# A change to a kernel

A Trainium2 kernel in raw Bass. Each change is traced through the code before it is run; then its result is given, and at the end why.

## The inputs

From the reference program:

~~~python
kernel_name = 'mk_adj_preln_d4_adj_128_38d3dd'
~~~

The reference program's inputs, by name, type and shape:

~~~text
x: float32 [64, 256, 128]
adj: float32 [256, 256]
L0_gnn_b_lin: float32 [256]
L0_gnn_a: float32 [256]
L1_gnn_Wi: float32 [128, 128]
L1_gnn_bi: float32 [128]
L1_gnn_We: float32 [256, 1]
L1_gnn_be: float32 [1]
L1_gnn_Wn: float32 [256, 128]
L1_gnn_bn: float32 [128]
L1_gnn_Wm: float32 [256, 128]
L1_gnn_bm: float32 [128]
L2_gnn_q: float32 [128, 128]
L2_gnn_k: float32 [128, 128]
L2_gnn_v: float32 [128, 128]
L3_gnn_w3_w: float32 [128, 256]
L3_gnn_w3_b: float32 [128]
L3_gnn_u3_w: float32 [128, 128]
L3_gnn_u3_b: float32 [128]
L3_gnn_w4_w: float32 [128, 256]
L3_gnn_w4_b: float32 [128]
L3_gnn_w5_w: float32 [128, 256]
L3_gnn_w5_b: float32 [128]
L3_gnn_u5_w: float32 [128, 128]
L3_gnn_u5_b: float32 [128]
~~~

## The kernel

This version passes the check below. Parts that the changes do not touch are left out, as marked.

~~~python
from contextlib import ExitStack
import concourse.bass as bass
from concourse import mybir
F32 = mybir.dt.float32
ALU = mybir.AluOpType
ACT = mybir.ActivationFunctionType
AXIS = mybir.AxisListType
P = 128
N = 256
NB = N // P
E = 256
EC = E // P
NEG_SLOPE0 = 0.2
# ... lines 14 to 17 left out
GROUPS = 4
ROWS = P // GROUPS
LOTS_B = EC * ROWS
LOTS = 2 * LOTS_B
BLOCKS = GROUPS * NB
RING = 8
ROUNDS = LOTS // RING
LEAD = 3
POST = dict(score=5, exp=6, transpose=10, copy=11, aggregate=12, tanh=14, residual=15)
PRE = dict(stats=40, norm=43, transpose=46, copy=49, project=57, evacuate=61)
# ... lines 28 to 31 left out
LN3 = dict(stats=2, norm=5, transpose=9, copy=10)
L3_AT, L3_PERIOD = 12, 22
L3 = dict(message=0, copy=2, gates=4, reset=7, update=9, candidate=10, z_gate=12, tanh=13, state=15, transpose=18, back=20)
# ... lines 35 to 45 stand in the diff
    for half in (0, LOTS_B):
        put(vector, POST, half, score=7, transpose=1.5, residual=3.4)
# ... lines 48 to 56 stand in the diff
    put(scalar, L2, 0, copy=9.6, tanh=9.6, exp=9.5)
# ... lines 58 to 74 stand in the diff
        for at in (POST["score"], POST["transpose"], PRE["stats"]):
            spare[half + at] += 1
    for at in (LN1["stats"], LN2["stats"], LN3["stats"], L1["elu"], L1["recv_elu"], L2["residual"]):
        spare[at] += 1
    for s in range(STEPS):
# ... lines 80 to 85 stand in the diff
    PAIRS = BATCHES // 2
    x_rows = x.rearrange("b (r p) d -> b p r d", p=P)
    out_rows = out.rearrange("b (r p) d -> b p r d", p=P)
# ... lines 89 to 96 left out
        def at(self, per_turn, more):
            if self.it is None:
                return per_turn * self.m + more
            return self.it * per_turn + (2 * per_turn + more)
    def need(eng, sem, value):
        if isinstance(value, int) and value <= 0:
            return
        eng.wait_ge(sem, value)
# ... lines 105 to 111 left out
    with ExitStack() as ctx:
        def sb(name, shape):
            return ctx.enter_context(nc.sbuf_tensor(name, shape, F32))
        def bank(name):
            return ctx.enter_context(nc.psum_tensor(name, [P, 512], F32))
        def sem(name):
            return ctx.enter_context(nc.semaphore(name))
        ident = sb("ident", [P, P])
# ... lines 120 to 123 left out
        A = sb("A", [P, NB, N])
        AT = sb("AT", [P, NB, N])
        a_col = sb("a_col", [P, EC])
        a_lin = sb("a_lin", [P, EC])
# ... lines 128 to 135 stand in the diff
        Wi = sb("Wi", [P, P])
        We = sb("We", [P, 2])
        be = sb("be", [P, 1])
        We_tgt_wide = sb("We_tgt_wide", [P, P])
        Wn = sb("Wn", [P, 2, P])
        Wm = sb("Wm", [P, 2, P])
        bm_half = sb("bm_half", [1, P])
        cols = sb("cols", [P, 7])
        bias3 = sb("bias3", [P, 3])
        raw2 = sb("raw2", [P, 2, P])
        Wv = sb("Wv", [P, P])
# ... lines 147 to 151 left out
        qT, kT, u3T, u5T_half = (turned[:, n, :] for n in range(4))
        X0 = sb("X0", [P, 2, NB, P])
# ... lines 154 to 160 stand in the diff
        mv0 = sb("mv0", [P, NB, 2])
        var0 = sb("var0", [P, NB])
# ... lines 163 to 187 left out
        h1T = sb("h1T", [P, 2 * N])
        exp1 = sb("exp1", [P, 2 * N])
        xhT = sb("xhT", [P, 2 * N])
        xh = sb("xh", [P, 4, P])
        src_bias = sb("src_bias", [P, 4])
        edge = sb("edge", [P, 2, NB, N])
        aggT = sb("aggT", [P, 2 * N])
        selfT = sb("selfT", [P, 2 * N])
        exp1r = sb("exp1r", [P, 2 * N])
        recvT = sb("recvT", [P, 2 * N])
        h2T = sb("h2T", [P, 2 * N])
        YT = sb("YT", [P, 2 * N])
        HV = sb("HV", [P, 4, P + 1])
# ... lines 201 to 208 left out
        rh = sb("rh", [P, 2 * N])
        cand = sb("cand", [P, 2 * N])
# ... lines 211 to 217 stand in the diff
        gp_const, dve_const, pe_const = sem("gp_const"), sem("dve_const"), sem("pe_const")
# ... lines 219 to 228 stand in the diff
        ln_stats = [sem(f"ln{n}_stats") for n in (1, 2, 3)]
        ln_mv = [sem(f"ln{n}_mv") for n in (1, 2, 3)]
        ln_eps = [sem(f"ln{n}_eps") for n in (1, 2, 3)]
        ln_rstd = [sem(f"ln{n}_rstd") for n in (1, 2, 3)]
        ln_shift = [sem(f"ln{n}_shift") for n in (1, 2, 3)]
        h_ready = [sem(f"h{n}_ready") for n in (1, 2, 3)]
        hT_psum = [sem(f"h{n}T_psum") for n in (1, 2, 3)]
        hT_ready = [sem(f"h{n}T_ready") for n in (1, 2, 3)]
        xh_psum, xh_exp, xh_min, xhT_ready = (sem(n) for n in "xh_psum xh_exp xh_min xhT_ready".split())
        edge_psum, src_ready, xh_ready, edge_tanh, edge_ready = (sem(n) for n in "edge_psum src_ready xh_ready edge_tanh edge_ready".split())
        agg1_psum, aggT_ready, selfT_ready = (sem(n) for n in "agg1_psum aggT_ready selfT_ready".split())
        recv_psum, recv_exp, recv_min, recvT_ready = (sem(n) for n in "recv_psum recv_exp recv_min recvT_ready".split())
        out1_psum, x2_ready = sem("out1_psum"), sem("x2_ready")
        y_psum, yT_ready, hv_ready, logit_psum, tanh2_ready = (sem(n) for n in "y_psum yT_ready hv_ready logit_psum tanh2_ready".split())
        exp2_ready, weight2_ready, agg2_psum, inv2_ready, x3_ready = (sem(n) for n in "exp2_ready weight2_ready agg2_psum inv2_ready x3_ready".split())
        x3_held = sem("x3_held")
        m_psum, mT_ready, r_psum, tr_ready, rh_ready, z_psum, tz_ready = (sem(n) for n in "m_psum mT_ready r_psum tr_ready rh_ready z_psum tz_ready".split())
        cand_psum, cand_ready, diff_ready, gated_ready = (sem(n) for n in "cand_psum cand_ready diff_ready gated_ready".split())
        state_ready, state_psum, state_back = (sem(n) for n in "state_ready state_psum state_back".split())
        out_ready, out_stored = sem("out_ready"), sem("out_stored")
# ... lines 249 to 258 left out
        def _(sp):
            def load(dst, src, done=loaded_rest):
                sp.dma_start(dst, src, allow_slow_non_contiguous=True).then_inc(done, 16)
            sp.sem_inc(out_stored, 16)
# ... lines 263 to 303 left out
        def _(gp):
            gp.memset(ident[:], 0.0).then_inc(gp_const, 1)
# ... lines 306 to 311 stand in the diff
                gp.tensor_tensor(minus_mean_, mean, minus_one[:, 0:width], ALU.mult)
                gp.tensor_tensor(eps_var, var_, eps[:, 0:width], ALU.add).then_inc(sem_eps, 1)
                gp.wait_ge(sem_eps, value)
                gp.tensor_tensor(rstd_, eps_var, minus_half[:, 0:width], ALU.pow).then_inc(sem_rstd, 1)
                gp.wait_ge(sem_rstd, value)
                gp.tensor_tensor(shift_, minus_mean_, rstd_, ALU.mult).then_inc(sem_shift, 1)
            def pre(value):
                norm_factors(mv0[:, :, 0], mv0[:, :, 1], var0[:], rstd0[:], minus_mean0[:], shift0[:], NB,
                             pre_mv, pre_eps, pre_rstd, pre_shift, value)
# ... lines 321 to 330 stand in the diff
                        if t == ln["stats"] and runs:
                            norm(n, turn)
            run_turns(gp, body)
        @block.vector
        def _(dve):
            def constant(ins, step, done=dve_const):
                ins.then_inc(done, 1)
                dve.wait_ge(done, step)
            def setup_layer0():
                constant(dve.memset(a_window[:], 0.0), 2)
                dve.wait_ge(loaded, 16 * LOADS0)
                dve.tensor_scalar(a_window[:, :, ROWS - 1:ROWS], a_col[:].unsqueeze(2), 1.0 - NEG_SLOPE0, None, ALU.mult)
# ... lines 343 to 353 stand in the diff
                    dve.memset(ones[:], 1.0)
                    dve.memset(HV[:, :, P:P + 1], 1.0)
                    dve.tensor_copy(We_tgt_wide[:], We[:, 1:2].to_broadcast([P, P]))
# ... lines 357 to 363 left out
                if t == SETUP_REST["vector_turned"]:
                    dve.wait_ge(pe_rest_const, 1)
                    dve.tensor_copy(turned[:, 0:3], R1[:, 0:3 * P].rearrange("p (n k) -> p n k", n=3))
                    dve.tensor_scalar(turned[:, 3], R1[:, 3 * P:4 * P], 0.5, None, ALU.mult)
                    constant(dve.tensor_copy(W345[:], R0[:, 0:3 * P].rearrange("p (n k) -> p n k", n=3)), 5, dve_rest_const)
                    constant(dve.tensor_tensor(W345[:, 0], W345[:, 0], W345[:, 1], ALU.subtract), DVE_REST_TURNED, dve_rest_const)
# ... lines 370 to 422 stand in the diff
                                                        lin_i[:, y, r:r + 1], ALU.subtract, ALU.add)
                    last.then_inc(exp_bias_ready, 1)
# ... lines 425 to 431 stand in the diff
                    dve.wait_ge(tanh0_ready, value)
                    dve.scalar_tensor_tensor(X1[:, NB * y:NB * y + NB], tanh0[:], 0.5, X0[:, y], ALU.mult,
                                             ALU.add).then_inc(x1_ready, 1)
            def stats(t, ln, n, src, pair):
                if t == ln["stats"]:
# ... lines 437 to 443 stand in the diff
                        last = dve.bn_aggr(mv[:, n, r], st[:, n, r])
                    last.then_inc(ln_mv[n], 1)
# ... lines 446 to 452 stand in the diff
                pair = turn.at(1, 0)
                if t == LN1["stats"]:
# ... lines 455 to 461 stand in the diff
                if t == L1["mask"]:
                    dve.wait_ge(edge_tanh, pair)
                    for y in range(2):
                        last = dve.scalar_tensor_tensor(edge[:, y], edge[:, y], 1.0, maskT[:], ALU.add, ALU.mult)
                    last.then_inc(edge_ready, 1)
                if t == L1["agg_copy"]:
# ... lines 468 to 474 stand in the diff
                                      ALU.add).then_inc(x2_ready, 1)
            def layer2(t, turn):
# ... lines 477 to 480 left out
                if t == L2["mask"]:
                    dve.wait_ge(exp2_ready, pair)
                    dve.tensor_tensor(weight2[:], weight2[:], AT[:].unsqueeze(1).to_broadcast([P, 2, NB, N]),
# ... lines 484 to 497 stand in the diff
            def layer3(t, turn):
                pair = turn.at(1, -1)
                if t == LN3["stats"]:
# ... lines 501 to 505 left out
                for cols_, blocks_, _, gates, step, _ in layer3_parts(turn, s):
                    if p == L3["update"]:
                        dve.wait_ge(tr_ready, step)
                        dve.scalar_tensor_tensor(rh[:, cols_], tr[:, cols_], 1.0, h3T[:, cols_], ALU.add, ALU.mult).then_inc(rh_ready, 1)
# ... lines 510 to 521 stand in the diff
                    if p == L3["back"] and s == STEPS - 1:
                        dve.wait_ge(state_psum, step)
                        dve.wait_ge(out_stored, turn.at(32, -48))
                        dve.tensor_tensor(OUT[:, blocks_], rows(gates[:, cols_]), X3_held[:, blocks_], ALU.add).then_inc(out_ready, 1)
# ... lines 526 to 550 left out
        def _(act):
            def blocks(turn, t):
                y, p = divmod(t, LOTS_B)
                row, c = divmod(p, EC)
                place, rnd = t % RING, t // RING
# ... lines 556 to 566 stand in the diff
                    act.wait_ge(pre_shift, value)
                    for r in range(NB):
                        last = act.activation(H0[:, y, r], X0[:, y, r], ACT.Relu, bias=shift0[:, r:r + 1], scale=rstd0[:, r:r + 1])
                    last.then_inc(h0_ready, 1)
                if p == PRE["copy"]:
# ... lines 572 to 582 stand in the diff
                    for r in range(NB):
                        last = act.activation(prob[:, r], S[y][:, r * N:(r + 1) * N], ACT.Exp, bias=exp_bias[:, r:r + 1],
                                              accum_out=row_sum[:, r:r + 1])
                    last.then_inc(prob_ready, 1)
                if p == POST["copy"]:
                    act.wait_ge(probT_psum, value)
                    act.activation(probT[:], PB[:].rearrange("p (r i) -> p r i", r=NB), ACT.Copy).then_inc(probT_ready, 1)
                if p == POST["tanh"]:
                    act.wait_ge(attn_psum, value)
                    act.wait_ge(half_inv_ready, value)
# ... lines 593 to 601 left out
            def layer1(t, turn):
                pair = turn.at(1, 0)
                norm(t, LN1, 0, X1, h1, pair)
                if t == LN1["copy"]:
                    act.wait_ge(hT_psum[0], pair)
# ... lines 607 to 616 stand in the diff
                        for r in range(NB):
                            n = NB * y + r
                            last = act.activation(edge[:, y, r], S[1][:, y * N:(y + 1) * N], ACT.Tanh,
                                                  bias=src_bias[:, n:n + 1], scale=0.5)
# ... lines 621 to 643 stand in the diff
                if t == L2["exp"]:
                    act.wait_ge(tanh2_ready, pair)
                    act.activation(weight2[:], logit2[:], ACT.Exp, scale=LOGIT_BOUND2).then_inc(exp2_ready, 1)
            def layer3(t, turn):
                pair = turn.at(1, -1)
                norm(t, LN3, 2, X3_held, h3, pair)
                if t == LN3["copy"]:
                    act.wait_ge(hT_psum[2], pair)
                    act.activation(h3T[:], R0[:], ACT.Copy).then_inc(hT_ready[2], 1)
# ... lines 653 to 655 left out
                for cols_, blocks_, messages, gates, step, _ in layer3_parts(turn, s):
                    if p == L3["copy"]:
                        act.wait_ge(m_psum, step)
                        act.activation(mT[:, cols_], messages[:, cols_], ACT.Copy).then_inc(mT_ready, 1)
                    if p == L3["reset"]:
                        act.wait_ge(r_psum, step)
                        act.activation(tr[:, cols_], gates[:, cols_], ACT.Tanh, bias=bias3[:, 1:2], scale=0.5).then_inc(tr_ready, 1)
                    if p == L3["z_gate"]:
                        act.wait_ge(z_psum, step)
                        act.activation(tz[:, cols_], gates[:, cols_], ACT.Tanh, bias=bias3[:, 0:1], scale=0.5).then_inc(tz_ready, 1)
                    if p == L3["tanh"]:
                        act.wait_ge(cand_psum, step)
                        act.activation(cand[:, cols_], messages[:, cols_], ACT.Tanh, bias=bias3[:, 2:3]).then_inc(cand_ready, 1)
                    if p == L3["back"] and s < STEPS - 1:
                        act.wait_ge(state_psum, step)
                        act.activation(h3[:, blocks_], rows(gates[:, cols_]), ACT.Copy).then_inc(state_back, 1)
# ... lines 672 to 692 left out
        def _(pe):
            def mm(dst, lhsT, rhs, start=True, stop=True):
                return pe.matmul(dst, lhsT, rhs, start=start, stop=stop)
            def setup_layer0():
                pe.wait_ge(gp_const, 2)
                pe.wait_ge(loaded, 16 * LOADS0)
                for j in range(NB):
                    for i in range(NB):
# ... lines 701 to 711 stand in the diff
                    pe.wait_ge(loaded_rest, 16 * LOADS_REST)
                    for n, w in enumerate((raw2[:, 0], raw2[:, 1], rawu[:, 0], rawu[:, 1])):
                        pe.transpose(R1[:, n * P:(n + 1) * P], w, ident[:])
# ... lines 715 to 718 left out
                if t == SETUP_REST["product"]:
                    pe.wait_ge(dve_rest_const, DVE_REST_TURNED)
                    mm(R0[:, 0:P], qT, kT).then_inc(pe_rest_const, 1)
                if t == SETUP_REST["ready"]:
                    pe.wait_ge(dve_rest_const, DVE_REST_ALL)
            def lot(turn, t):
                y, p = divmod(t, LOTS_B)
                row, c = divmod(p, EC)
                place, rnd = t % RING, t // RING
                if p == 0:
                    need(pe, prob_ready, turn.at(2, y - 1))
                    if y == 0:
                        need(pe, x3_ready, turn.at(1, -1))
# ... lines 732 to 744 stand in the diff
                last.then_inc(freed[place], 1)
            def pre(p, y, value, bank_read=None):
                if p == PRE["transpose"]:
                    pe.wait_ge(h0_ready, value)
# ... lines 749 to 751 left out
                if p == PRE["project"]:
                    pe.wait_ge(h0T_ready, value)
                    if bank_read is not None:
# ... lines 755 to 764 stand in the diff
                    for j in range(NB):
                        for i in range(NB):
                            last = pe.transpose(PB[:, j * N + i * P:j * N + (i + 1) * P], prob[:, i, j * P:(j + 1) * P], ident[:])
                    last.then_inc(probT_psum, 1)
                if p == POST["aggregate"]:
                    pe.wait_ge(probT_ready, value)
# ... lines 771 to 774 left out
            def turn_blocks(n, bank_):
                for r in range(4):
                    last = pe.transpose(bank_[:, r * P:(r + 1) * P], (h1, h2, h3)[n][:, r], ident[:])
                last.then_inc(hT_psum[n], 1)
            def layer1(t, turn):
                pair = turn.at(1, 0)
                if t == LN1["transpose"]:
                    pe.wait_ge(h_ready[0], pair)
# ... lines 783 to 812 stand in the diff
                        mm(S[1][:, n * P:(n + 1) * P], ones[0:1, :], bm_half[:], True, False)
                        mm(S[1][:, n * P:(n + 1) * P], recvT[:, n * P:(n + 1) * P], Wm[:, 0], False, False)
                        last = mm(S[1][:, n * P:(n + 1) * P], xhT[:, n * P:(n + 1) * P], Wm[:, 1], False, True)
                    last.then_inc(out1_psum, 1)
            def layer2(t, turn):
# ... lines 818 to 842 stand in the diff
                                          HV[:, NB * y + r], r == 0, r == NB - 1)
                    last.then_inc(agg2_psum, 1)
            def layer3(t, turn):
# ... lines 846 to 852 left out
                for cols_, blocks_, messages, gates, step, back in layer3_parts(turn, s):
                    if p == L3["message"]:
                        if s == 0:
                            pe.wait_ge(hT_ready[2], pair)
# ... lines 857 to 862 left out
                    if p == L3["gates"]:
                        pe.wait_ge(mT_ready, step)
                        mm(gates[:, cols_], W345[:, 1], mT[:, cols_], True, False)
                        mm(gates[:, cols_], u3T, h3T[:, cols_], False, True).then_inc(r_psum, 1)
                        mm(messages[:, cols_], W345[:, 2], mT[:, cols_], True, False)
                    if p == L3["candidate"]:
                        pe.wait_ge(tr_ready, step)
                        pe.matmul(gates[:, cols_], W345[:, 0], mT[:, cols_], start=False, stop=True,
                                  skip_group_check=True).then_inc(z_psum, 1)
                        pe.wait_ge(rh_ready, step)
                        mm(messages[:, cols_], u5T_half, rh[:, cols_], False, True).then_inc(cand_psum, 1)
# ... lines 874 to 881 left out
            pe.wait_ge(dve_const, DVE_CONST_ALL)
# ... lines 883 to 907 left out
def kernel(**inputs):
# ... lines 909 to 913 left out
    for name in _INS:
        a = np.ascontiguousarray(inputs[name])
        arrays[f"in_{name}"] = a
        args.append(nc.dram_tensor(f"in_{name}", a.shape, mybir.dt.from_np(a.dtype), kind="ExternalInput").ap())
# ... lines 918 to 921 left out
~~~

## The check

Each version is built for the chip and then run in the instruction-level simulator with its race detector on. The run must end, and the outputs must be finite and agree with the reference within bounds. A version can fail by a data race, a semaphore race, a deadlock, NaN or inf, wrong values, a read of memory that it has not written, or a refusal by the build. The simulator fills memory that was never written with NaN and refuses most reads of bytes that still belong to an earlier tile.

## Change 1, to the kernel above

~~~diff
--- before.py
+++ after.py
@@ -35,11 +35,12 @@
 SRC_COLS = slice(2 * N - 4, 2 * N)
 LOADS0, LOADS_REST = 3, 21
 SETUP_REST = dict(vector_raw=12, transpose=14, vector_turned=20, product=24, vector_product=30, ready=34)
-DVE_CONST_A_LIN, DVE_CONST_ALL = 4, 7
+DVE_CONST_A_LIN, DVE_CONST_ALL = 4, 9
 DVE_REST_TURNED, DVE_REST_ALL = 6, 7
-VECTOR_BLOCK, SCALAR_BLOCK = 2.63, 3.62
+VECTOR_BLOCK, VECTOR_START, SCALAR_BLOCK, POOL_BLOCK = 2.67, 0.69, 3.57, 4.5
+LARGEST = 3.4028234e38
 def stage_costs():
-    vector, scalar = [0.0] * LOTS, [0.0] * LOTS
+    vector, scalar, pool = [0.0] * LOTS, [0.0] * LOTS, [0.0] * LOTS
     def put(costs, table, at, **stages):
         for name, cost in stages.items():
             costs[at + table[name]] += cost
@@ -48,9 +49,11 @@
         put(scalar, POST, half, exp=10, copy=4.8, tanh=5)
         put(vector, PRE, half, stats=5.5, evacuate=0.6)
         put(scalar, PRE, half, norm=5, copy=2.6, evacuate=12)
+        put(pool, PRE, half, stats=20)
     for ln in (LN1, LN2, LN3):
         put(vector, ln, 0, stats=11)
         put(scalar, ln, 0, norm=10, copy=4.8)
+        put(pool, ln, 0, stats=20)
     put(vector, L1, 0, elu=10, edge_copy=1.3, mask=12, agg_copy=6, recv_elu=10, residual=6)
     put(scalar, L1, 0, exp=5.7, edge_copy=4.8, tanh=14.2, agg_copy=4.8, recv_exp=5.7)
     put(vector, L2, 0, mask=11.4, residual=11.8)
@@ -58,17 +61,21 @@
     for s in range(STEPS):
         put(vector, L3, L3_AT + s * L3_PERIOD, update=6, state=18)
         put(scalar, L3, L3_AT + s * L3_PERIOD, copy=4.8, reset=5.7, z_gate=5.7, tanh=5.7, back=4.8 if s < STEPS - 1 else 0)
-    return vector, scalar
+    return vector, scalar, pool
 def share_blocks():
-    vector, scalar = stage_costs()
-    shares, v, s = [], 0.0, 0.0
+    vector, scalar, pool = stage_costs()
+    shares, v, s, q = [], 0.0, 0.0, 0.0
     for t in range(LOTS):
-        n = min(range(1, BLOCKS), key=lambda n: max(v + (BLOCKS - n) * VECTOR_BLOCK, s + n * SCALAR_BLOCK))
-        shares.append(n)
-        v += (BLOCKS - n) * VECTOR_BLOCK + vector[t]
-        s += n * SCALAR_BLOCK + scalar[t]
+        def ends(share):
+            d, g, a = share
+            return sorted((v + VECTOR_START * (1 + d % 2) + d * VECTOR_BLOCK, q + g * POOL_BLOCK, s + a * SCALAR_BLOCK), reverse=True)
+        d, g, a = min(((d, BLOCKS - d - a, a) for d in range(1, BLOCKS) for a in range(1, BLOCKS - d)), key=ends)
+        shares.append((d, g, a))
+        v += VECTOR_START * (1 + d % 2) + d * VECTOR_BLOCK + vector[t]
+        q += g * POOL_BLOCK + pool[t]
+        s += a * SCALAR_BLOCK + scalar[t]
     return shares
-ACT_BLOCKS = share_blocks()
+SHARES = share_blocks()
 def spare_blocks():
     spare = [0] * LOTS
     for half in (0, LOTS_B):
@@ -80,6 +87,29 @@
         spare[L3_AT + s * L3_PERIOD + L3["state"]] += 2
     return spare
 SPARE_BLOCKS = spare_blocks()
+def vector_pieces(t):
+    left, held = SHARES[t][0], []
+    for _ in range(SPARE_BLOCKS[t]):
+        if left >= 2:
+            size = 2 if left >= 4 and left % 2 == 0 else 1
+            held.insert(0, (left - size, left))
+            left -= size
+    first = [(0, left - left % 2)] if left > 1 else []
+    if left % 2:
+        first.append((left - 1, left))
+    return first + held, len(first)
+PIECES = [vector_pieces(t) for t in range(LOTS)]
+def group_half(n):
+    return divmod(n, NB)
+def node(t, n):
+    row = t % LOTS_B // EC
+    g, half = group_half(n)
+    return half * P + g * ROWS + row
+def scalar_runs(y, c, n):
+    mine = [n >= BLOCKS - SHARES[y * LOTS_B + row * EC + c][2] for row in range(ROWS)]
+    edges = [row for row in range(ROWS) if mine[row] and (row == 0 or not mine[row - 1])]
+    ends = [row + 1 for row in range(ROWS) if mine[row] and (row == ROWS - 1 or not mine[row + 1])]
+    return list(zip(edges, ends))
 def gnn_stack(nc, x, adj, L0_b, L0_a, L1_Wi, L1_bi, L1_We, L1_be, L1_Wn, L1_bn, L1_Wm, L1_bm, L2_q, L2_k, L2_v,
               L3_w3_w, L3_w3_b, L3_u3_w, L3_u3_b, L3_w4_w, L3_w4_b, L3_w5_w, L3_w5_b, L3_u5_w, L3_u5_b, out):
     BATCHES = x.shape[0]
@@ -128,8 +158,12 @@
         a_lin_wide = sb("a_lin_wide", [P, EC, P])
         a_window = sb("a_window", [P, EC, 2 * ROWS - 1])
         b0_col = sb("b0_col", [P, EC])
-        w_lin = sb("w_lin", [P, 3])
-        w2_lin_wide = sb("w2_lin_wide", [P, P])
+        AT_minus = sb("AT_minus", [P, N])
+        w_lin = sb("w_lin", [P, 4])
+        w_lin4 = sb("w_lin4", [P, 4])
+        w2_lin = sb("w2_lin", [P, 1])
+        by_max = sb("by_max", [P, EC, 2, NB, P])
+        lin_w = sb("lin_w", [P, 2, NB, P])
         A_bias = sb("A_bias", [P, NB, N])
         maskT = sb("maskT", [P, NB, N])
         maskT_tmp = sb("maskT_tmp", [P, NB, N])
@@ -154,7 +188,7 @@
         H0 = sb("H0", [P, 2, NB, P])
         H0T = sb("H0T", [P, 2, N])
         U = sb("U", [P, 2, EC, N])
-        V = sb("V", [P, 2, EC, N])
+        W = sb("W", [P, 2, EC, N])
         lin_i = sb("lin_i", [P, 2, NB])
         ring = sb("ring", [P, RING, GROUPS, NB * N])
         st0 = sb("st0", [P, NB, 6])
@@ -211,7 +245,7 @@
         diff = sb("diff", [P, 2 * N])
         gated = sb("gated", [P, 2 * N])
         S = [bank("S0"), bank("S1")]
-        V_bank = [bank("V0"), bank("V1")]
+        W_bank = [bank("W0"), bank("W1")]
         PA, PB = bank("PA"), bank("PB")
         R0, R1 = bank("R0"), bank("R1")
         loaded = sem("loaded")
@@ -219,10 +253,12 @@
         loaded_rest, dve_rest_const, pe_rest_const = sem("loaded_rest"), sem("dve_rest_const"), sem("pe_rest_const")
         by_dve = [sem(f"by_dve{n}") for n in range(RING)]
         by_act = [sem(f"by_act{n}") for n in range(RING)]
+        by_pool = [sem(f"by_pool{n}") for n in range(RING)]
+        mask_ones, mask_set = sem("mask_ones"), sem("mask_set")
         freed = [sem(f"freed{n}") for n in range(RING)]
         x_loaded, pre_stats, pre_mv, pre_eps, pre_rstd = (sem(n) for n in "x_loaded pre_stats pre_mv pre_eps pre_rstd".split())
         pre_shift, h0_ready, h0T_psum, h0T_ready = (sem(n) for n in "pre_shift h0_ready h0T_psum h0T_ready".split())
-        uv_psum, u_ready, v_ready = (sem(n) for n in "uv_psum u_ready v_ready".split())
+        uw_psum, u_ready, w_ready = (sem(n) for n in "uw_psum u_ready w_ready".split())
         max_ready, exp_bias_ready, prob_ready = (sem(n) for n in "max_ready exp_bias_ready prob_ready".split())
         probT_psum, probT_ready, inv_ready, half_inv_ready = (sem(n) for n in "probT_psum probT_ready inv_ready half_inv_ready".split())
         attn_psum, tanh0_ready, x1_ready = (sem(n) for n in "attn_psum tanh0_ready x1_ready".split())
@@ -306,6 +342,15 @@
             gp.wait_ge(gp_const, 1)
             gp.affine_select(out=ident[:], in_=ident[:], compare_op=ALU.not_equal, fill=1.0, base=0,
                              pattern=[[-1, P]], channel_multiplier=1).then_inc(gp_const, 1)
+            gp.memset(by_max[:], 1.0).then_inc(mask_ones, 1)
+            gp.wait_ge(mask_ones, 1)
+            for y in range(2):
+                for c in range(EC):
+                    for n in range(BLOCKS):
+                        g, half = group_half(n)
+                        for first, end in scalar_runs(y, c, n):
+                            gp.memset(by_max[:, c, y, half, g * ROWS + first:g * ROWS + end], 0.0)
+            gp.sem_inc(mask_set, 1)
             gp.wait_ge(dve_const, 1)
             def norm_factors(mean, var_, eps_var, rstd_, minus_mean_, shift_, width, sem_in, sem_eps, sem_rstd, sem_shift, value):
                 gp.wait_ge(sem_in, value)
@@ -321,10 +366,27 @@
             def norm(n, turn):
                 norm_factors(mv[:, n, :, 0], mv[:, n, :, 1], var[:, n], rstd[:, n], minus_mean[:, n], shift[:, n], 4,
                              ln_mv[n], ln_eps[n], ln_rstd[n], ln_shift[n], turn.at(1, -(n // 2)))
+            def blocks(turn, t):
+                y, p = divmod(t, LOTS_B)
+                row, c = divmod(p, EC)
+                place, rnd = t % RING, t // RING
+                d, count, _ = SHARES[t]
+                need(gp, freed[place], turn.at(ROUNDS, rnd))
+                if p == 0:
+                    gp.wait_ge(u_ready, turn.at(2, y + 1))
+                    gp.wait_ge(w_ready, turn.at(2, y + 1))
+                for n in range(d, d + count):
+                    g, half = group_half(n)
+                    i = node(t, n)
+                    last = gp.tensor_scalar(ring[:, place, g, half * N:(half + 1) * N], W[:, y, c], LARGEST,
+                                            U[:, y, c, i:i + 1], ALU.min, ALU.max)
+                last.then_inc(by_pool[place], 1)
             pre(1)
             def body(turn):
                 for t in range(LOTS):
                     y, p = divmod(t, LOTS_B)
+                    if turn.has_main:
+                        blocks(turn, t)
                     if p == PRE["stats"] and turn.has_main and (y == 0 or turn.pre_next):
                         pre(turn.at(2, y + 2))
                     for n, (ln, runs) in enumerate(((LN1, turn.has_l12), (LN2, turn.has_l12), (LN3, turn.has_l3))):
@@ -343,11 +405,19 @@
                 constant(dve.tensor_scalar(a_lin[:], a_col[:], NEG_SLOPE0, None, ALU.mult), 3)
                 constant(dve.tensor_copy(a_lin_wide[:], a_lin[:].unsqueeze(2).to_broadcast([P, EC, P])), DVE_CONST_A_LIN)
                 dve.wait_ge(pe_const, 1)
+                dve.tensor_scalar(AT_minus[:], R0[:, N:2 * N], -1.0, None, ALU.mult)
                 constant(dve.tensor_copy(AT[:], R0[:].rearrange("p (r i) -> p r i", r=NB)), 5)
                 dve.wait_ge(pe_const, 2)
-                constant(dve.tensor_copy(w_lin[:], R1[:, 0:3]), 6)
-                dve.tensor_copy(w2_lin_wide[:], w_lin[:, 1:2].to_broadcast([P, P]))
-                constant(dve.tensor_scalar(A_bias[:], A[:], w_lin[:, 2:3], None, ALU.add), DVE_CONST_ALL)
+                constant(dve.tensor_copy(w_lin[:], R1[:, 0:4]), 6)
+                dve.tensor_tensor(w2_lin[:], w_lin[:, 1:2], w_lin[:, 2:3], ALU.add)
+                constant(dve.tensor_scalar(w_lin4[:], w_lin[:], (1.0 - NEG_SLOPE0) / NEG_SLOPE0, None, ALU.mult), 7)
+                dve.tensor_scalar(A_bias[:], A[:], w_lin[:, 3:4], None, ALU.add)
+                dve.wait_ge(mask_set, 1)
+                wide = lin_w[:].rearrange("p y r i -> p (y r i)")
+                constant(dve.scalar_tensor_tensor(wide, by_max[:, 0].rearrange("p y r i -> p (y r i)"), w_lin4[:, 1:2],
+                                                  w2_lin[:].to_broadcast([P, 2 * NB * P]), ALU.mult, ALU.add), 8)
+                constant(dve.scalar_tensor_tensor(wide, by_max[:, 1].rearrange("p y r i -> p (y r i)"), w_lin4[:, 2:3],
+                                                  wide, ALU.mult, ALU.add), DVE_CONST_ALL)
             def setup_rest(t):
                 if t == SETUP_REST["vector_raw"]:
                     dve.wait_ge(loaded_rest, 16 * LOADS_REST)
@@ -370,53 +440,62 @@
                 if t == SETUP_REST["vector_product"]:
                     dve.wait_ge(pe_rest_const, 2)
                     constant(dve.tensor_copy(G[:], R0[:, 0:P]), DVE_REST_ALL, dve_rest_const)
-            lot = dict(blocks=0, done=0)
+            lot = dict(pieces=[], done=0)
             def start_lot(turn, t):
-                lot.update(turn=turn, t=t, blocks=BLOCKS - ACT_BLOCKS[t], done=0)
+                pieces, at_once = PIECES[t]
+                lot.update(turn=turn, t=t, pieces=pieces, done=0)
                 need(dve, freed[t % RING], turn.at(ROUNDS, t // RING))
                 if t % LOTS_B == 0:
-                    y = t // LOTS_B
-                    dve.wait_ge(u_ready, turn.at(2, y + 1))
-                    dve.wait_ge(v_ready, turn.at(2, y + 1))
-                while lot["done"] < max(1, lot["blocks"] - SPARE_BLOCKS[t]):
-                    one_block()
-            def one_block():
-                if lot["done"] == lot["blocks"]:
+                    dve.wait_ge(u_ready, turn.at(2, t // LOTS_B + 1))
+                while lot["done"] < at_once:
+                    one_piece()
+            def one_piece():
+                if lot["done"] == len(lot["pieces"]):
                     return
-                y, p = divmod(lot["t"], LOTS_B)
+                t = lot["t"]
+                y, p = divmod(t, LOTS_B)
                 row, c = divmod(p, EC)
-                place = lot["t"] % RING
-                g, half = divmod(lot["done"], NB)
-                i = half * P + g * ROWS + row
-                block_ = dve.tensor_scalar(ring[:, place, g, half * N:(half + 1) * N], V[:, y, c],
-                                           U[:, y, c, i:i + 1], 0.0, ALU.add, ALU.max)
+                place = t % RING
+                first, end = lot["pieces"][lot["done"]]
+                g, half = group_half(first)
+                w = W_bank[y][:, c * N:(c + 1) * N]
+                if end - first == 1:
+                    i = node(t, first)
+                    piece = dve.tensor_tensor(ring[:, place, g, half * N:(half + 1) * N],
+                                              U[:, y, c, i:i + 1].to_broadcast([P, N]), w, ALU.max)
+                else:
+                    groups = (end - first) // NB
+                    u = U[:, y, c].rearrange("p (h g w) -> p g h w", h=NB, g=GROUPS)[:, g:g + groups, :, row]
+                    piece = dve.tensor_tensor(ring[:, place, g:g + groups].rearrange("p g (h j) -> p g h j", h=NB),
+                                              u.unsqueeze(3).to_broadcast([P, groups, NB, N]),
+                                              w.unsqueeze(1).unsqueeze(1).to_broadcast([P, groups, NB, N]), ALU.max)
                 lot["done"] += 1
-                if lot["done"] == lot["blocks"]:
-                    block_.then_inc(by_dve[place], 1)
+                if lot["done"] == len(lot["pieces"]):
+                    piece.then_inc(by_dve[place], 1)
             def finish_lot():
-                while lot["done"] < lot["blocks"]:
-                    one_block()
+                while lot["done"] < len(lot["pieces"]):
+                    one_piece()
             def pre(p, y, value):
                 if p == PRE["stats"]:
                     dve.wait_ge(x_loaded, value * 16)
                     for r in range(NB):
                         last = dve.bn_stats(st0[:, r], X0[:, y, r])
                     last.then_inc(pre_stats, 1)
-                    one_block()
+                    one_piece()
                     dve.wait_ge(pre_stats, value)
                     dve.memset(wait_carrier[:], 0.0)
                     for r in range(NB):
                         last = dve.bn_aggr(mv0[:, r], st0[:, r])
                     last.then_inc(pre_mv, 1)
                 if p == PRE["evacuate"]:
-                    dve.wait_ge(uv_psum, value)
+                    dve.wait_ge(uw_psum, value)
                     dve.tensor_copy(lin_i[:, y], PA[:, N:N + NB])
             def post(p, y, value, lots_done):
                 if p == POST["score"]:
                     dve.wait_ge(freed[RING - 1], lots_done)
                     dve.tensor_reduce(neg_max[:], S[y][:].rearrange("p (r j) -> p r j", r=NB), AXIS.X, ALU.max,
                                       negate=True).then_inc(max_ready, 1)
-                    one_block()
+                    one_piece()
                     dve.wait_ge(max_ready, value)
                     for r in range(NB):
                         last = dve.scalar_tensor_tensor(exp_bias[:, r:r + 1], neg_max[:, r:r + 1], lin_i[:, y, r:r + 1],
@@ -425,7 +504,7 @@
                 if p == POST["transpose"]:
                     dve.wait_ge(prob_ready, value)
                     dve.reciprocal(inv_sum[:], row_sum[:]).then_inc(inv_ready, 1)
-                    one_block()
+                    one_piece()
                     dve.wait_ge(inv_ready, value)
                     dve.tensor_scalar(half_inv[:], inv_sum[:], 0.5, None, ALU.mult).then_inc(half_inv_ready, 1)
                 if p == POST["residual"]:
@@ -437,7 +516,7 @@
                     for r in range(4):
                         last = dve.bn_stats(st[:, n, r], src[:, r])
                     last.then_inc(ln_stats[n], 1)
-                    one_block()
+                    one_piece()
                     dve.wait_ge(ln_stats[n], pair)
                     dve.memset(wait_carrier[:], 0.0)
                     for r in range(4):
@@ -446,7 +525,7 @@
             def elu(bank_, bias, exp_, dst, sem_exp, sem_min, sem_out, turn):
                 dve.wait_ge(sem_exp, turn.at(1, 0))
                 dve.tensor_scalar(exp_[:], exp_[:], 1.0, 1.0, ALU.min, ALU.subtract).then_inc(sem_min, 1)
-                one_block()
+                one_piece()
                 dve.wait_ge(sem_min, turn.at(1, 0))
                 dve.scalar_tensor_tensor(dst[:], bank_[:], bias, exp_[:], ALU.add, ALU.max).then_inc(sem_out, 1)
             def layer1(t, turn):
@@ -455,7 +534,7 @@
                     dve.wait_ge(x1_ready, turn.at(2, 0))
                 stats(t, LN1, 0, X1, pair)
                 if t == L1["elu"]:
-                    elu(V_bank[1], cols[:, 0:1], exp1, xhT, xh_exp, xh_min, xhT_ready, turn)
+                    elu(W_bank[1], cols[:, 0:1], exp1, xhT, xh_exp, xh_min, xhT_ready, turn)
                 if t == L1["edge_copy"]:
                     dve.wait_ge(edge_psum, pair)
                     dve.tensor_scalar(src_bias[:], PA[:, SRC_COLS], be[:], 0.5, ALU.add, ALU.mult).then_inc(src_ready, 1)
@@ -468,7 +547,7 @@
                     dve.wait_ge(agg1_psum, pair)
                     dve.tensor_tensor(selfT[:], xhT[:], S[1][:], ALU.mult).then_inc(selfT_ready, 1)
                 if t == L1["recv_elu"]:
-                    elu(V_bank[1], cols[:, 1:2], exp1r, recvT, recv_exp, recv_min, recvT_ready, turn)
+                    elu(W_bank[1], cols[:, 1:2], exp1r, recvT, recv_exp, recv_min, recvT_ready, turn)
                 if t == L1["residual"]:
                     dve.wait_ge(out1_psum, pair)
                     dve.tensor_tensor(X2[:], S[1][:].rearrange("p (r d) -> p r d", r=4), X1[:],
@@ -484,14 +563,14 @@
                                       ALU.mult).then_inc(weight2_ready, 1)
                 if t == L2["residual"]:
                     dve.wait_ge(agg2_psum, pair)
-                    for y, bank_ in enumerate((S[0], V_bank[0])):
+                    for y, bank_ in enumerate((S[0], W_bank[0])):
                         sums = bank_[:, 0:NB * (P + 1)].rearrange("p (r d) -> p r d", r=NB)
                         last = dve.reciprocal(inv2[:, NB * y:NB * y + NB], sums[:, :, P])
                     last.then_inc(inv2_ready, 1)
-                    one_block()
+                    one_piece()
                     dve.wait_ge(inv2_ready, pair)
                     for n in range(4):
-                        bank_, r = (S[0], V_bank[0])[n // NB], n % NB
+                        bank_, r = (S[0], W_bank[0])[n // NB], n % NB
                         last = dve.scalar_tensor_tensor(X3[:, n], bank_[:, r * (P + 1):r * (P + 1) + P], inv2[:, n:n + 1],
                                                         X2[:, n], ALU.mult, ALU.add)
                     last.then_inc(x3_ready, 1)
@@ -510,12 +589,12 @@
                     if p == L3["state"]:
                         dve.wait_ge(cand_ready, step)
                         dve.tensor_tensor(diff[:, cols_], cand[:, cols_], h3T[:, cols_], ALU.subtract).then_inc(diff_ready, 1)
-                        one_block()
+                        one_piece()
                         dve.wait_ge(diff_ready, step)
                         dve.wait_ge(tz_ready, step)
                         dve.scalar_tensor_tensor(gated[:, cols_], tz[:, cols_], 1.0, diff[:, cols_], ALU.add,
                                                  ALU.mult).then_inc(gated_ready, 1)
-                        one_block()
+                        one_piece()
                         dve.wait_ge(gated_ready, step)
                         dve.scalar_tensor_tensor(h3T[:, cols_], gated[:, cols_], 0.5, h3T[:, cols_], ALU.mult,
                                                  ALU.add).then_inc(state_ready, 1)
@@ -556,11 +635,11 @@
                 need(act, freed[place], turn.at(ROUNDS, rnd))
                 if p == 0:
                     act.wait_ge(u_ready, turn.at(2, y + 1))
-                for n in range(BLOCKS - ACT_BLOCKS[t], BLOCKS):
-                    g, half = divmod(n, NB)
-                    i = half * P + g * ROWS + row
-                    last = act.activation(ring[:, place, g, half * N:(half + 1) * N], V_bank[y][:, c * N:(c + 1) * N], ACT.Relu,
-                                          bias=U[:, y, c, i:i + 1])
+                for n in range(BLOCKS - SHARES[t][2], BLOCKS):
+                    g, half = group_half(n)
+                    i = node(t, n)
+                    last = act.activation(ring[:, place, g, half * N:(half + 1) * N], W_bank[y][:, c * N:(c + 1) * N], ACT.Relu,
+                                          bias=U[:, y, c, i:i + 1], scale=-1.0)
                 last.then_inc(by_act[place], 1)
             def pre(p, y, value):
                 if p == PRE["norm"]:
@@ -572,11 +651,11 @@
                     act.wait_ge(h0T_psum, value)
                     act.activation(H0T[:, y], PA[:, 0:N], ACT.Copy).then_inc(h0T_ready, 1)
                 if p == PRE["evacuate"]:
-                    act.wait_ge(uv_psum, value)
+                    act.wait_ge(uw_psum, value)
                     for c in range(EC):
                         last = act.activation(U[:, y, c], PB[:, c * N:(c + 1) * N], ACT.Identity, bias=b0_col[:, c:c + 1])
                     last.then_inc(u_ready, 1)
-                    act.activation(V[:, y], V_bank[y][:].rearrange("p (c n) -> p c n", c=EC), ACT.Copy).then_inc(v_ready, 1)
+                    act.activation(W[:, y], W_bank[y][:].rearrange("p (c n) -> p c n", c=EC), ACT.Copy).then_inc(w_ready, 1)
             def post(p, y, value):
                 if p == POST["exp"]:
                     act.wait_ge(exp_bias_ready, value)
@@ -607,10 +686,10 @@
                     act.activation(h1T[:], S[1][:], ACT.Copy).then_inc(hT_ready[0], 1)
                 if t == L1["exp"]:
                     act.wait_ge(xh_psum, pair)
-                    act.activation(exp1[:], V_bank[1][:], ACT.Exp, bias=cols[:, 0:1]).then_inc(xh_exp, 1)
+                    act.activation(exp1[:], W_bank[1][:], ACT.Exp, bias=cols[:, 0:1]).then_inc(xh_exp, 1)
                 if t == L1["edge_copy"]:
                     act.wait_ge(edge_psum, pair)
-                    act.activation(xh[:], V_bank[1][:].rearrange("p (r d) -> p r d", r=4), ACT.Copy).then_inc(xh_ready, 1)
+                    act.activation(xh[:], W_bank[1][:].rearrange("p (r d) -> p r d", r=4), ACT.Copy).then_inc(xh_ready, 1)
                 if t == L1["tanh"]:
                     act.wait_ge(src_ready, pair)
                     for y in range(2):
@@ -621,23 +700,23 @@
                     last.then_inc(edge_tanh, 1)
                 if t == L1["agg_copy"]:
                     act.wait_ge(agg1_psum, pair)
-                    act.activation(aggT[:], V_bank[1][:], ACT.Copy).then_inc(aggT_ready, 1)
+                    act.activation(aggT[:], W_bank[1][:], ACT.Copy).then_inc(aggT_ready, 1)
                 if t == L1["recv_exp"]:
                     act.wait_ge(recv_psum, pair)
-                    act.activation(exp1r[:], V_bank[1][:], ACT.Exp, bias=cols[:, 1:2]).then_inc(recv_exp, 1)
+                    act.activation(exp1r[:], W_bank[1][:], ACT.Exp, bias=cols[:, 1:2]).then_inc(recv_exp, 1)
             def layer2(t, turn):
                 pair = turn.at(1, 0)
                 norm(t, LN2, 1, X2, h2, pair)
                 if t == LN2["copy"]:
                     act.wait_ge(hT_psum[1], pair)
-                    act.activation(h2T[:], V_bank[0][:], ACT.Copy).then_inc(hT_ready[1], 1)
+                    act.activation(h2T[:], W_bank[0][:], ACT.Copy).then_inc(hT_ready[1], 1)
                 if t == L2["copy"]:
                     act.wait_ge(y_psum, pair)
                     act.activation(YT[:], S[0][:], ACT.Copy).then_inc(yT_ready, 1)
-                    act.activation(HV[:, :, 0:P], V_bank[0][:].rearrange("p (r d) -> p r d", r=4), ACT.Copy).then_inc(hv_ready, 1)
+                    act.activation(HV[:, :, 0:P], W_bank[0][:].rearrange("p (r d) -> p r d", r=4), ACT.Copy).then_inc(hv_ready, 1)
                 if t == L2["tanh"]:
                     act.wait_ge(logit_psum, pair)
-                    for y, bank_ in enumerate((S[0], V_bank[0])):
+                    for y, bank_ in enumerate((S[0], W_bank[0])):
                         last = act.activation(logit2[:, y], bank_[:].rearrange("p (r n) -> p r n", r=NB), ACT.Tanh,
                                               scale=float(P) ** -0.5 / LOGIT_BOUND2)
                     last.then_inc(tanh2_ready, 1)
@@ -701,11 +780,12 @@
                         last = pe.transpose(R0[:, j * N + i * P:j * N + (i + 1) * P], A[:, i, j * P:(j + 1) * P], ident[:])
                 last.then_inc(pe_const, 1)
                 pe.wait_ge(dve_const, DVE_CONST_A_LIN)
-                for j in range(2):
-                    for c in range(EC):
-                        mm(R1[:, j:j + 1], A[:, c, j * P:(j + 1) * P], a_lin[:, c:c + 1], c == 0, c == EC - 1)
                 for c in range(EC):
-                    last = mm(R1[:, 2:3], a_lin_wide[:, c], b0_col[:, c:c + 1], c == 0, c == EC - 1)
+                    mm(R1[:, 0:1], A[:, c, 0:P], a_lin[:, c:c + 1], c == 0, c == EC - 1)
+                for c in range(EC):
+                    mm(R1[:, 1 + c:2 + c], A[:, c, P:2 * P], a_lin[:, c:c + 1])
+                for c in range(EC):
+                    last = mm(R1[:, 3:4], a_lin_wide[:, c], b0_col[:, c:c + 1], c == 0, c == EC - 1)
                 last.then_inc(pe_const, 1)
             def setup_rest(t):
                 if t == SETUP_REST["transpose"]:
@@ -732,13 +812,14 @@
                     elif turn.has_l12:
                         pe.wait_ge(x2_ready, turn.at(1, 0))
                     pe.wait_ge(h0T_ready, turn.at(2, y + 1))
-                    pe.matmul(S[y][:].rearrange("p (r j) -> p r j", r=NB), w2_lin_wide[:],
-                              H0T[:, y].unsqueeze(1).to_broadcast([P, NB, N]), start=True, stop=False,
-                              skip_group_check=True)
+                    for r in range(NB):
+                        pe.matmul(S[y][:, r * N:(r + 1) * N], lin_w[:, y, r], H0T[:, y], start=r == 0, stop=False,
+                                  skip_group_check=True)
                     pe.matmul(S[y][:].rearrange("p (r j) -> p r j", r=NB), ident[:], A_bias[:], start=False, stop=False,
                               skip_group_check=True)
                 pe.wait_ge(by_dve[place], turn.at(ROUNDS, rnd + 1))
                 pe.wait_ge(by_act[place], turn.at(ROUNDS, rnd + 1))
+                pe.wait_ge(by_pool[place], turn.at(ROUNDS, rnd + 1))
                 for g in range(GROUPS):
                     last = pe.matmul(S[y][g * ROWS:(g + 1) * ROWS, :], a_window[:, c, ROWS - 1 - row:2 * ROWS - 1 - row],
                                      ring[:, place, g], start=False, stop=p == LOTS_B - 1, skip_group_check=True)
@@ -755,10 +836,10 @@
                         pe.wait_ge(*bank_read)
                     for r in range(NB):
                         mm(PA[:, N + r:N + r + 1], H0T[:, y, r * P:(r + 1) * P], w_lin[:, 0:1])
-                    for j, bank_ in enumerate((PB, V_bank[y])):
+                    for j, bank_ in enumerate((PB, W_bank[y])):
                         for c in range(EC):
-                            last = mm(bank_[:, c * N:(c + 1) * N], AT[:, j, c * P:(c + 1) * P], H0T[:, y])
-                    last.then_inc(uv_psum, 1)
+                            last = mm(bank_[:, c * N:(c + 1) * N], (AT[:, 0], AT_minus)[j][:, c * P:(c + 1) * P], H0T[:, y])
+                    last.then_inc(uw_psum, 1)
             def post(p, y, value):
                 if p == POST["transpose"]:
                     pe.wait_ge(prob_ready, value)
@@ -783,30 +864,30 @@
                     turn_blocks(0, S[1])
                 if t == L1["project"]:
                     pe.wait_ge(hT_ready[0], pair)
-                    mm(V_bank[1][:], Wi[:], h1T[:]).then_inc(xh_psum, 1)
+                    mm(W_bank[1][:], Wi[:], h1T[:]).then_inc(xh_psum, 1)
                 if t == L1["edge_terms"]:
                     pe.wait_ge(xhT_ready, pair)
                     mm(S[1][:], We_tgt_wide[:], xhT[:])
                     for n in range(4):
                         mm(PA[:, SRC_COLS.start + n:SRC_COLS.start + n + 1], xhT[:, n * P:(n + 1) * P], We[:, 0:1])
                     for n in range(4):
-                        last = pe.transpose(V_bank[1][:, n * P:(n + 1) * P], xhT[:, n * P:(n + 1) * P], ident[:])
+                        last = pe.transpose(W_bank[1][:, n * P:(n + 1) * P], xhT[:, n * P:(n + 1) * P], ident[:])
                     last.then_inc(edge_psum, 1)
                 if t == L1["aggregate"]:
                     pe.wait_ge(xh_ready, pair)
                     pe.wait_ge(edge_ready, pair)
                     for y in range(2):
                         for r in range(NB):
-                            mm(V_bank[1][:, y * N:(y + 1) * N], xh[:, NB * y + r], edge[:, y, r], r == 0, r == NB - 1)
+                            mm(W_bank[1][:, y * N:(y + 1) * N], xh[:, NB * y + r], edge[:, y, r], r == 0, r == NB - 1)
                     for y in range(2):
                         for r in range(NB):
                             last = mm(S[1][:, y * N:(y + 1) * N], ones[:], edge[:, y, r], r == 0, r == NB - 1)
                     last.then_inc(agg1_psum, 1)
                 if t == L1["receive"]:
                     pe.wait_ge(aggT_ready, pair)
-                    mm(V_bank[1][:], Wn[:, 0], aggT[:], True, False)
+                    mm(W_bank[1][:], Wn[:, 0], aggT[:], True, False)
                     pe.wait_ge(selfT_ready, pair)
-                    mm(V_bank[1][:], Wn[:, 1], selfT[:], False, True).then_inc(recv_psum, 1)
+                    mm(W_bank[1][:], Wn[:, 1], selfT[:], False, True).then_inc(recv_psum, 1)
                 if t == L1["out"]:
                     pe.wait_ge(recvT_ready, pair)
                     for n in range(4):
@@ -818,25 +899,25 @@
                 pair = turn.at(1, 0)
                 if t == LN2["transpose"]:
                     pe.wait_ge(h_ready[1], pair)
-                    turn_blocks(1, V_bank[0])
+                    turn_blocks(1, W_bank[0])
                 if t == L2["project"]:
                     pe.wait_ge(hT_ready[1], pair)
                     pe.wait_ge(prob_ready, turn.at(2, 1 if turn.has_main else 0))
                     mm(S[0][:], G[:], h2T[:])
                     for n in range(4):
-                        last = mm(V_bank[0][:, n * P:(n + 1) * P], h2T[:, n * P:(n + 1) * P], Wv[:])
+                        last = mm(W_bank[0][:, n * P:(n + 1) * P], h2T[:, n * P:(n + 1) * P], Wv[:])
                     last.then_inc(y_psum, 1)
                 if t == L2["scores"]:
                     pe.wait_ge(yT_ready, pair)
                     pe.wait_ge(hv_ready, pair)
-                    for y, bank_ in enumerate((S[0], V_bank[0])):
+                    for y, bank_ in enumerate((S[0], W_bank[0])):
                         for r in range(NB):
                             n = NB * y + r
                             last = mm(bank_[:, r * N:(r + 1) * N], h2T[:, n * P:(n + 1) * P], YT[:, y * N:(y + 1) * N])
                     last.then_inc(logit_psum, 1)
                 if t == L2["aggregate"]:
                     pe.wait_ge(weight2_ready, pair)
-                    for y, bank_ in enumerate((S[0], V_bank[0])):
+                    for y, bank_ in enumerate((S[0], W_bank[0])):
                         for i in range(NB):
                             for r in range(NB):
                                 last = mm(bank_[:, i * (P + 1):(i + 1) * (P + 1)], weight2[:, y, r, i * P:(i + 1) * P],
~~~

### Trace

1. Hunks in diff order.
- Constants: `DVE_CONST_ALL` 7 to 9; `POOL_BLOCK`, `VECTOR_START`, `LARGEST`.
- `stage_costs`, `share_blocks`: three-way `SHARES` (d, g, a) replace `ACT_BLOCKS`.
- New helpers `vector_pieces`, `PIECES`, `group_half`, `node`, `scalar_runs`.
- SBUF: new `AT_minus`, `w_lin4`, `w2_lin`, `by_max`, `lin_w`; `w_lin` 3 to 4 columns; `V` renamed `W`.
- Banks `V_bank` renamed `W_bank`. Semaphores `by_pool[8]`, `mask_ones`, `mask_set`; `uw_psum`, `w_ready` are renames.
- GpSimd: memsets of `by_max`, then `gp.sem_inc(mask_set, 1)`; new `blocks` writes `ring` from `W`, `U`.
- VectorE setup: writes `AT_minus`, `w2_lin`, `w_lin4`, `lin_w`; reads `by_max`.
- VectorE lots: pieces read `W_bank[y]` in PSUM; the `v_ready` wait is dropped.
- VectorE stages: `one_block` becomes `one_piece`; renames.
- ScalarE blocks: `scale=-1.0`; the rest are renames.
- TensorE: four columns in `R1`, a `lin_w` matmul per r, wait on `by_pool`, `AT_minus` projection; renames.

2. Shares. d runs from 1, a from 1 to 7−d, so g = 8−d−a ≥ 1. Every engine has at least one block per lot, and `last` is always bound in the GpSimd `blocks`. VectorE takes n in 0..d−1, GpSimd d..d+g−1, ScalarE 8−a..7. The three ranges are disjoint and cover the eight blocks.

3. Pieces. For d=4 with one spare: size 2, held (2,4), first (0,2). For d=3 with one spare: size 1, held (2,3), first (0,2). For d=5 with two spares: held (4,5), then left 4 gives (2,4), first (0,2). For d=2 with one spare: held (1,2), first (0,1). Pieces wider than one block start at an even index, so half = 0 and whole groups are written. The view `(h g w)` gives h·128 + g·32 + row, which equals `node`.

4. Arithmetic. With W = −V, max(U, W) = relu(U+V) − V, and ScalarE computes relu(−W + U) = relu(U+V). Blocks made by max lack 0.8·Σ a·V. `lin_w` restores it: `w_lin4` = 4·`w_lin` = (0.8/0.2)·`w_lin`, per chunk c, multiplied by `by_max`, which is 1 except on ScalarE's rows. Column r·128 + g·32 + row of `by_max` matches output partition g·32 + row and half r. The algebra agrees with the old sum.

5. Counts of `dve_const`. Printed steps are 2, 3, 4, 5, 6, 7, 8, 9, and the last equals `DVE_CONST_ALL` = 9. `w2_lin` reads `w_lin` after step 6, and step 7 follows it before the step 8 reader. `AT_minus` precedes step 5 on the same engine, and TensorE waits for 9. `R1[:, 0:4]` has all four columns written: 0, 1+c for c = 0, 1, and 3, each group finished before the next start. The step 8 and 9 instructions have SBUF inputs that all start at partition 0.

6. The mask. GpSimd writes `gp.memset(by_max[:], 1.0).then_inc(mask_ones, 1)` and waits for it, so the ones land before the zeros. The zero memsets `gp.memset(by_max[:, c, y, half, ...], 0.0)` carry no `then_inc`. They exist for certain: a ≥ 1 in every lot makes n = 7 ScalarE's on every row, so `scalar_runs(y, c, 7)` is [(0, 32)] and columns 96..127 of half 1 are zeroed for all four (y, c). The signal is `gp.sem_inc(mask_set, 1)`, a standalone increment. VectorE runs `dve.wait_ge(mask_set, 1)` and then reads all of `by_max[:, 0]` and `by_max[:, 1]`.

7. Does that increment show that the memsets have finished? The Trainium skill, "PSUM — Partial Sum Buffer", states that a semaphore operation is a sequencer-only instruction which waits only for earlier instructions to be dispatched, and that a completion signal must be attached to the producing instruction or a drain. So `mask_set` can reach 1 with zero memsets still in flight. Is there another chain from these memsets to the read? The earlier VectorE waits in `setup_layer0` are `loaded`, `pe_const` and its own `dve_const`. `pe_const` rests on `gp_const` ≥ 2, which comes from `affine_select`, issued before any `by_max` memset. `mask_ones` covers the ones only. The next completion increments on GpSimd are in `pre(1)`, which VectorE does not wait on before step 8. No printed line orders the GpSimd writes of zeros against the VectorE read of `by_max`. This is a data race in SBUF, in setup, before lot 0.

8. PSUM sharing of `W_bank[y]`. VectorE pieces now read `W_bank[y][:, c*N:(c+1)*N]` over 128 partitions. ScalarE blocks read the same slice for the same lot. At t=0 both pass `freed[0]` and `u_ready` ≥ the same value and start together, with nothing between them. The same skill page states that two engines on one bank and quadrant collide, reads against reads included. In addition, `u_ready` is raised before the ScalarE copy `W[:, y]` from `W_bank[y]`, and the dropped `v_ready` wait was what kept VectorE behind that copy. This is a bank conflict in every lot, met after the race of step 7.

9. Is `W_bank[y]` written before VectorE reads it? `u_ready` follows `act.wait_ge(uw_psum, value)`, and `uw_psum` is attached to the last projection matmul, so the write is complete. Later TensorE overwrites in layers 1 and 2 depend on the tables `L1`, `L2`, `LN1`, `LN2`, which are left out.

10. GpSimd blocks. Operands `W`, `U` and `ring` are SBUF, so PSUM is not touched. Reads follow `u_ready` and `w_ready` at p == 0, and writes follow `freed[place]`. `by_pool[place]` rises once per round, and TensorE waits for `turn.at(ROUNDS, rnd + 1)` as with the other two. `LARGEST` = 3.4028234e38 lies just under the fp32 maximum, so min(W, LARGEST) = W. Whether GpSimd accepts this min and max form with a pointer scalar, the Trainium skill does not say.

11. Deadlock question. GpSimd now blocks on `freed` before `pre` and `norm` at the same t. At lot t it needs TensorE's lot t−8, and its norm at t needs VectorE's stats at t, which come after `start_lot`. All three engines walk t in the same order, and the printed lines show no cycle. The VectorE and TensorE loop bodies are left out.

12. Score bank and space. `start=r == 0` clears the bits of `S[y]` once; r = 1 finds clear bits in columns 256..511 and overwrites, and `A_bias` then adds. New SBUF per partition is `by_max` 4096 + `lin_w` 2048 + `AT_minus` 1024 bytes, about 7 KiB; the total cannot be formed.

13. Weighing. Arithmetic, counts and coverage close. Two unordered accesses remain. The first met is the VectorE read of `by_max` behind a sequencer-only `mask_set`, which lacks an ordering on every schedule. The shared reads of `W_bank[y]` by ScalarE and VectorE come second and are of the same kind. A build refusal of the new GpSimd instruction or the broadcast operands is possible but not shown by the printed lines. The forecast is a data race.

Verdict before the run: it fails with a data race (chance of passing: 7 in 100).

### Result

The version failed with a data race.

~~~text
RaceCondition: Single-core race (core 0)
READ(by_max) without proper synchronization with prior op WRITE(by_max) which is Pool instruction #9, but this READ is only synchronized with Pool instructions through #8.
Prior Instruction I-160 :  PL Memset wait:S[mask_ones]>=1 out=[dt.float32@by_max_set+169:[[1024, 128], [1, 1]]] mode=Const constant=0 
Current Instruction I-2196 : DVE TensorScalarPtr wait:S[mask_set]>=1 out=[dt.float32@lin_w_set:[[512, 128], [1, 512]]] in=[dt.float32@by_max_set:[[1024, 128], [1, 512]], dt.float32@w_lin4_set+1:[[4, 128], [1, 1]], dt.float32@w2_lin_set:[[1, 128], [0, 512]]] op0=AluOpType.mult reverse0=False op1=AluOpType.add reverse1=False apply_transpose=False is_tensor_scalar_addr=False is_scalar_tensor_tensor=True is_tensor_tensor_scan=False negate_second_output=False  update:S[dve_const]++1
~~~

## Why change 1 failed

Another version passed the same check. Against the failing version (the hunks that bear on the fault; 2 others are left out):

~~~diff
--- before.py
+++ after.py
@@ -349,8 +349,8 @@
                     for n in range(BLOCKS):
                         g, half = group_half(n)
                         for first, end in scalar_runs(y, c, n):
-                            gp.memset(by_max[:, c, y, half, g * ROWS + first:g * ROWS + end], 0.0)
-            gp.sem_inc(mask_set, 1)
+                            last = gp.memset(by_max[:, c, y, half, g * ROWS + first:g * ROWS + end], 0.0)
+            last.then_inc(mask_set, 1)
             gp.wait_ge(dve_const, 1)
             def norm_factors(mean, var_, eps_var, rstd_, minus_mean_, shift_, width, sem_in, sem_eps, sem_rstd, sem_shift, value):
                 gp.wait_ge(sem_in, value)
@@ -446,7 +447,7 @@
                 lot.update(turn=turn, t=t, pieces=pieces, done=0)
                 need(dve, freed[t % RING], turn.at(ROUNDS, t // RING))
                 if t % LOTS_B == 0:
-                    dve.wait_ge(u_ready, turn.at(2, t // LOTS_B + 1))
+                    dve.wait_ge(w_ready, turn.at(2, t // LOTS_B + 1))
                 while lot["done"] < at_once:
                     one_piece()
             def one_piece():
@@ -635,10 +636,11 @@
                 need(act, freed[place], turn.at(ROUNDS, rnd))
                 if p == 0:
                     act.wait_ge(u_ready, turn.at(2, y + 1))
+                    act.wait_ge(w_ready, turn.at(2, y + 1))
                 for n in range(BLOCKS - SHARES[t][2], BLOCKS):
                     g, half = group_half(n)
                     i = node(t, n)
-                    last = act.activation(ring[:, place, g, half * N:(half + 1) * N], W_bank[y][:, c * N:(c + 1) * N], ACT.Relu,
+                    last = act.activation(ring[:, place, g, half * N:(half + 1) * N], W[:, y, c], ACT.Relu,
                                           bias=U[:, y, c, i:i + 1], scale=-1.0)
                 last.then_inc(by_act[place], 1)
             def pre(p, y, value):
~~~

The message pairs a GpSimd zero memset of `by_max` (I-160, `constant=0`) with VectorE's `scalar_tensor_tensor` into `lin_w` (I-2196), which reads 512 elements of `by_max` from offset 0, that is `by_max[:, 0]`. Offset 169 is c=0, y=0, half=1, column 41 (169 = 128 + 32 + 9), inside that range.

The zero memsets carry no `then_inc`, and the signal is the standalone `gp.sem_inc(mask_set, 1)`. The rule comes from the Trainium skill, "PSUM — Partial Sum Buffer": a semaphore operation is a sequencer-only instruction that waits for earlier instructions to be dispatched, not completed, so a completion signal belongs on the producing instruction or on a drain. `dve.wait_ge(mask_set, 1)` can therefore pass while zeros are in flight. The message agrees: the read is synchronized with Pool instructions through #8, and the memset is #9.

The repair binds `last = gp.memset(...)` and writes `last.then_inc(mask_set, 1)`, so the increment follows the completion of the final memset. That cures the fault.

A chip is exposed too (not run): a stale 1.0 would add the `w_lin4` correction to `lin_w` on a ScalarE row.

The trace's second fault, ScalarE and VectorE reading `W_bank[y]` together, is absent from the passing version: ScalarE reads `W[:, y, c]` in SBUF, and both engines wait on `w_ready`.

The trace in hindsight. The forecast was right. Steps 6 and 7 decided it: they found the zero memsets without `then_inc`, classed `gp.sem_inc(mask_set, 1)` as a dispatch-only signal, and showed that no other chain reaches the read of `by_max`.

Step 8's conflict on `W_bank[y]` was not reached in the failing run; the passing version removes those shared reads, so it remains unconfirmed by a run. The doubt of steps 10 and 13 about a build refusal is settled, since this version was built and simulated. Steps 9, 11 and 12 rested on left-out lines (the layer tables, the loop bodies, the space total) and said so.

To carry over. When a change adds a hand-off of newly written data between engines in raw Bass, check that the increment is attached with `then_inc` to the writing instruction, to a later compute instruction of the same engine or to a drain; a standalone `sem_inc` after the writes, with no wait for them and no drain in between, shows only that they were dispatched.
